# A change to a kernel

A Trainium2 kernel in raw Bass. Each change is traced through the code before it is run; then its result is given, and at the end why.

## The inputs

From the reference program:

~~~python
kernel_name = 'mk_cond_resid_d4_seqx_r4_8ca259'
~~~

The reference program's inputs, by name, type and shape:

~~~text
x: float32 [64, 64, 512]
itok_B_0_3: int32 [64]
itok_B_0_6: int32 [64]
itok_B_0_7: int32 [64]
itok_B_1_198: int32 [64]
L0_cond_W_base: float32 [512, 512]
L0_cond_Wt: float32 [512, 512]
L0_cond_A: float32 [4, 16, 512]
L0_cond_B_w: float32 [4, 512, 16]
L0_cond_Wp: float32 [512, 512]
L0_cond_scaling: float32 [4]
L1_cond_W: float32 [512, 512]
L1_cond_A: float32 [8, 16, 512]
L1_cond_Bm: float32 [8, 512, 16]
L1_cond_scalings: float32 [8]
L2_cond_weights: float32 [8, 64, 64]
L3_cond_weights: float32 [200, 64, 64]
~~~

## The kernel

This version passes the check below. Parts that the changes do not touch are left out, as marked.

~~~python
from contextlib import ExitStack
import concourse.bass as bass
from concourse import mybir
ALU = mybir.AluOpType
ACT = mybir.ActivationFunctionType
F32 = mybir.dt.float32
F32R = mybir.dt.float32r
I32 = mybir.dt.int32
PART = 128
BATCH = 64
SEQ = 64
D = 512
RANK = 16
# ... lines 14 to 17 left out
KC = D // PART
PAIRS = BATCH * SEQ // PART
QUAD = 4
QUADS = PAIRS // QUAD
W3_FIRST = 12
W3_TURN = 4
# ... lines 24 to 26 left out
ZR = 4 * RANK
W2J = E2 * SEQ // PART
def wait(eng, sem, value):
    if not isinstance(value, int) or value > 0:
        eng.wait_ge(sem, value)
def build(nc, x, e0_ids, e1_ids, e2_ids, e3_ids, w_base, w_t, a0, b0, w_p, s0, w1, a1, b1, s1, w2, w3, out):
    ctx = ExitStack()
    with ctx:
        def sb(name, shape, dt=F32, of=ctx):
            return of.enter_context(nc.sbuf_tensor(name, shape, dt))
        def sem(name):
            return ctx.enter_context(nc.semaphore(name))
        v_table = nc.dram_tensor("v_table", [EF * RANK + R1, D], F32, kind="Internal").ap()
        ident = sb("ident", [PART, PART])
        ident2 = sb("ident2", [PART, SEQ])
        blank = sb("blank", [PART, PART])
        owner = sb("owner", [PART, E1])
        ids = sb("ids", [PART, 4, BATCH], I32)
        ids_row = sb("ids_row", [1, 4, BATCH], I32)
        ids_f = sb("ids_f", [1, 4, BATCH], F32R)
        ones_row = sb("ones_row", [1, PART], F32R)
        one = sb("one", [1, PART])
        code_part = sb("code_part", [1, 3, BATCH], I32)
        ef_code = sb("ef_code", [1, PAIRS], I32)
        ef_code2 = sb("ef_code2", [1, PAIRS // 2], I32)
        g_code = sb("g_code", [1, QUADS], I32)
        lane = sb("lane", [PART, PAIRS], I32)
        lane64 = sb("lane64", [PART, PAIRS], I32)
        w3_rows = sb("w3_rows", [PART, PAIRS], I32)
# ... lines 56 to 58 left out
        ef_ids = sb("ef_ids", [PART, 3, BATCH])
        v_rows = sb("v_rows", [PART, 2, QUADS], I32)
        first = ExitStack()
        w1_sb = sb("w1_sb", [PART, KC, KC, PART], of=first)
        wp_sb = sb("wp_sb", [PART, KC, D], of=first)
        first.close()
        g01 = sb("g01", [PART, 2, KC, D], F32R)
        second = ExitStack()
# ... lines 67 to 76 stand in the diff
        yy = [sb(f"yy{u}", [PART, KC, 2, PART], F32R) for u in range(QUAD)]
        wb = sb("wb", [PART, 2, KC, D], F32R)
        g1 = sb("g1", [PART, 2, KC, D], F32R)
        a0_sb = sb("a0_sb", [R0, D])
        a1_sb = sb("a1_sb", [PART, D])
        b0_sb = sb("b0_sb", [PART, E0, KC, RANK])
        b1_sb = sb("b1_sb", [PART, E1, KC, RANK])
        s0_sb = sb("s0_sb", [PART, E0])
        s1_sb = sb("s1_sb", [PART, E1])
        w2_sb = sb("w2_sb", [PART, W2J, SEQ])
        b0_now = sb("b0_now", [PART, KC, E0, RANK])
        b1_by = sb("b1_by", [PART, KC, E1, RANK])
        a0T = sb("a0T", [PART, KC, R0])
        a1T = sb("a1T", [PART, 2, KC, R1], F32R)
        vu = sb("vu", [PART, D])
        v0T = sb("v0T", [PART, KC, 2, R0], F32R)
        gu1T = sb("gu1T", [PART, D])
        v1 = sb("v1", [PART, D])
        cross_sum = sb("cross_sum", [PART, R0])
        cross = sb("cross", [PART, 2, R0])
        v0g1_low = sb("v0g1_low", [R0, D])
        v0g1 = sb("v0g1", [PART, D])
        v_tab = sb("v_tab", [PART, E1 // 2, D])
        u_tab = sb("u_tab", [PART, KC, E0 + E1, RANK])
# ... lines 101 to 118 stand in the diff
        ident2_set = sem("ident2_set")
        ids_in, ids_f_set = sem("ids_in"), sem("ids_f_set")
        ids_spread, ids_set = sem("ids_spread"), sem("ids_set")
        a1_in = sem("a1_in")
        w1_in = [sem(f"w1_in{k}") for k in range(KC)]
        wb_in = [sem(f"wb_in{k}") for k in range(KC)]
        a0_in, wt_in = sem("a0_in"), sem("wt_in")
        wp_in = [sem(f"wp_in{h}") for h in range(2)]
        b0_in, b1_in, w2_in = sem("b0_in"), sem("b1_in"), sem("w2_in")
        w3_in = [sem(f"w3_in{n}") for n in range(3)]
        w3_more = sem("w3_more")
        w1_plus, wb_plus = sem("w1_plus"), sem("wb_plus")
        b_scaled = sem("b_scaled")
        w3_plus = sem("w3_plus")
        setup_ps = sem("setup_ps")
        setup_act = sem("setup_act")
        setup_dve = sem("setup_dve")
        table_out = sem("table_out")
        iota_set, code_step, code_set, rows_set = sem("iota_set"), sem("code_step"), sem("code_set"), sem("rows_set")
        v_rows_set = sem("v_rows_set")
        w2_placed = sem("w2_placed")
        p_done, p_set = sem("p_done"), sem("p_set")
        x_in = [sem(f"x_in{h}") for h in range(2)]
        y_done, yh_set, yl_set = sem("y_done"), sem("yh_set"), sem("yl_set")
        yf_set = sem("yf_set")
        u_placed = sem("u_placed")
        z_done, z_set = sem("z_done"), sem("z_set")
        v_in = sem("v_in")
        v_done = sem("v_done")
        o_done, o_set, o_set_dve = sem("o_done"), sem("o_set"), sem("o_set_dve")
        o_out = [sem(f"o_out{h}") for h in range(2)]
        x_rows = x.rearrange("(n b) s d -> n (b s) d", b=2).rearrange("n p d -> p n d")
        out_rows = out.rearrange("(n b) s d -> n (b s) d", b=2).rearrange("n p d -> p n d")
# ... lines 152 to 158 stand in the diff
                     "g01_0", "g01_1", "g01_2", "g01_3"]
# ... lines 160 to 172 stand in the diff
        def bank_of(name):
            return bank[ORDER[name]]
        block = ctx.enter_context(nc.Block())
        @block.sync
        def _(sp):
# ... lines 178 to 180 left out
            def load_wb(k):
                sp.dma_start(wb_sb[:, k, :], wb_rows[:, k, :]).then_inc(wb_in[k], 16)
            for k in range(KC):
                sp.dma_start(w1_sb[:, k, :, :], w1_rows[:, k, :, :]).then_inc(w1_in[k], 16)
                if k < 2:
                    load_wb(k)
            for h in range(2):
                sp.dma_start(wp_sb[:, 2 * h:2 * h + 2, :], wp_rows[:, 2 * h:2 * h + 2, :]).then_inc(wp_in[h], 16)
            load_wb(2)
            sp.dma_start(a1_sb[:, :], a1.rearrange("f r d -> (f r) d")).then_inc(a1_in, 16)
            sp.dma_start(a0_sb[:, :], a0.rearrange("e r d -> (e r) d")).then_inc(a0_in, 16)
            sp.dma_start(w2_sb[:, :, :], w2.rearrange("e (a j) d -> (e a) j d", j=W2J)).then_inc(w2_in, 16)
            sp.dma_start(s0_sb[:, :], s0.partition_broadcast(PART)).then_inc(b0_in, 16)
            sp.dma_start(b0_sb[:, :, :, :], b0.rearrange("e (p s) r -> p e s r", s=KC)).then_inc(b0_in, 16)
            sp.dma_start(wt_sb[:, :, :], w_t.rearrange("(c p) d -> p c d", p=PART)).then_inc(wt_in, 16)
# ... lines 196 to 207 stand in the diff
                sp.dma_start(out_rows[:, PAIRS - QUAD + u, :], o_sb[:, u, :]).then_inc(o_out[u // 2], 16)
            def store(i, h):
                sp.wait_ge(o_set, 2 * i + h + 1)
# ... lines 211 to 234 stand in the diff
                sp.wait_ge(o_out[h], 16 * (QUADS - 1) + 32)
        @block.gpsimd
        def _(pool):
            nc.gpsimd.memset(ident[:, :], 0.0).then_inc(ones_set, 1)
            nc.gpsimd.iota(lane[:, :], pattern=[[0, PAIRS]], base=0, channel_multiplier=1).then_inc(iota_set, 1)
# ... lines 240 to 243 left out
            nc.gpsimd.affine_select(out=owner[:, :], in_=owner[:, :], compare_op=ALU.is_ge, fill=0.0,
                                    base=0, pattern=[[-RANK, E1]], channel_multiplier=1).then_inc(ones_set, 1)
            pool.wait_ge(ones_set, 3)
            nc.gpsimd.affine_select(out=owner[:, :], in_=owner[:, :], compare_op=ALU.is_ge, fill=0.0,
                                    base=RANK - 1, pattern=[[RANK, E1]], channel_multiplier=-1).then_inc(ident_set, 1)
            def gather_w3(pairs):
                for j in pairs:
                    pool.indirect_dma_start(
                        out=w3_all[:, j, :], out_offset=None, in_=w3_flat,
                        in_offset=bass.IndirectOffsetOnAxis(ap=w3_rows[:, j:j + 1], axis=0)
                    ).then_inc(w3_in[min(j // QUAD, 2)] if j < W3_FIRST else w3_more, 16)
            def fetch_v(i):
                wait(pool, v_done, 2 * QUAD * i)
                for h in range(2):
                    pool.indirect_dma_start(
                        out=v_sel[:, h, :], out_offset=None, in_=v_table,
                        in_offset=bass.IndirectOffsetOnAxis(ap=v_rows[:, h, i:i + 1], axis=0)
                    ).then_inc(v_in, 16)
            def place_u(i, h):
                code = pool.value_load(ef_code2[0:1, bass.ds(QUAD // 2 * i + h, 1)], min_val=0, max_val=(E0 * E1) ** 4 - 1)
                for u in range(2):
                    for b in range(2):
# ... lines 266 to 272 stand in the diff
                pool.wait_ge(wb_in[k], 16)
                blk = wb_sb[:, k, PART * k:PART * k + PART]
                nc.gpsimd.tensor_tensor(blk, blk, ident[:, :], ALU.add).then_inc(wb_plus, 1)
# ... lines 276 to 282 left out
            gather_w3(range(0, 1))
            plus_wb(2)
            gather_w3(range(1, 5))
            plus_wb(3)
# ... lines 287 to 312 stand in the diff
                act.dma_start(ids_row[:, n, :], t.partition_broadcast(1)).then_inc(ids_in, 16)
            def read(name, dst, src):
                act.wait_ge(setup_ps, place[name] + 1)
                nc.scalar.activation(dst, src, ACT.Copy).then_inc(setup_act, 1)
            def high(dst, src):
                nc.scalar.activation(dst, src, ACT.Copy).then_inc(setup_act, 1)
# ... lines 319 to 333 left out
            read("vu", vu[:, :], bank_of("vu"))
# ... lines 335 to 338 left out
                 bank_of("v1").rearrange("p (s n) -> p s n", s=KC))
            act.wait_ge(setup_dve, DVE_DONE["vuT"])
            read("vuT", u_tab[:, :, 0:E0, :].rearrange("p k e r -> p k (e r)"), vuT[:, :, 1, :])
# ... lines 342 to 397 stand in the diff
        @block.vector
        def _(dve):
            def link(ins):
# ... lines 401 to 404 left out
            def find_w3_rows():
                dve.wait_ge(iota_set, 1)
                for b in range(2):
                    half = slice(SEQ * b, SEQ * b + SEQ)
                    link(nc.vector.tensor_scalar(lane64[half, :], lane[half, :], float(-SEQ * b), None, ALU.add))
                    last = nc.vector.scalar_tensor_tensor(
                        out=w3_rows[half, :], in0=ids[half, 3, :].rearrange("p (j b) -> p b j", b=2)[:, b],
                        scalar=float(SEQ), in1=lane64[half, :], op0=ALU.mult, op1=ALU.add)
# ... lines 413 to 415 left out
            def find_row_shift():
# ... lines 417 to 420 left out
                for g in range(4):
                    rows = slice(2 * RANK * g, 2 * RANK * g + 2 * RANK)
                    link(nc.vector.scalar_tensor_tensor(
                        out=row_shift[rows, :], in0=is_e[rows, :], scalar=float(RANK - EF * RANK), in1=lane[rows, 0:1],
# ... lines 425 to 427 left out
            def find_v_rows():
                dve.wait_ge(ids_set, 1)
# ... lines 430 to 434 left out
                for g in range(4):
                    rows = slice(2 * RANK * g, 2 * RANK * g + 2 * RANK)
                    step = 5 - 2 * (g % 2)
                    pick = ef_ids[rows, 2, :].rearrange("p (i c) -> p c i", i=QUADS)[:, g:g + step + 1:step]
                    nc.vector.scalar_tensor_tensor(
                        out=v_rows[rows, :, :], in0=pick, scalar=float(RANK),
                        in1=row_shift[rows, :].unsqueeze(2).to_broadcast([2 * RANK, 2, QUADS]),
                        op0=ALU.mult, op1=ALU.add).then_inc(v_rows_set, 1)
# ... lines 443 to 447 left out
            def read(name, dst, src, in1, op):
                dve.wait_ge(setup_ps, place[name] + 1)
                nc.vector.tensor_tensor(dst, src, in1, op).then_inc(setup_dve, 1)
            def low(dst, src, high, ready):
                dve.wait_ge(setup_act, ACT_DONE[ready])
                nc.vector.tensor_tensor(dst, src, high.bitcast(F32), ALU.subtract).then_inc(setup_dve, 1)
# ... lines 454 to 456 left out
            def low_wb(k):
                if k == 0:
                    dve.wait_ge(setup_dve, DVE_DONE["wb_high_0"])
                    nc.vector.tensor_tensor(wb[:, 1, 0, :], wb_sb[:, 0, :], wb[:, 0, 0, :].bitcast(F32),
                                            ALU.subtract).then_inc(setup_dve, 1)
# ... lines 462 to 467 left out
            nc.vector.tensor_copy(ones_row[:, :], one[:, :]).then_inc(ids_f_set, 1)
            dve.wait_ge(ident_set, 2)
            for b in range(2):
                half = slice(SEQ * b, SEQ * b + SEQ)
# ... lines 472 to 474 left out
            nc.vector.tensor_copy(wb[:, 0, 0, :], wb_sb[:, 0, :]).then_inc(setup_dve, 1)
            low_wb(0)
            low_g1(0)
            dve.wait_ge(ids_in, 64)
            nc.vector.tensor_copy(ids_f[:, :, :], ids_row[:, :, :]).then_inc(ids_f_set, 1)
# ... lines 480 to 486 stand in the diff
            link(nc.vector.scalar_tensor_tensor(out=code_part[:, 0, :], in0=ids_row[:, 1, :], scalar=float(E0),
                                                in1=ids_row[:, 0, :], op0=ALU.mult, op1=ALU.add))
            ef = code_part[:, 0, :].rearrange("p (j b) -> p b j", b=2)
# ... lines 490 to 495 left out
            for to in (code_part[:, 1, 0:BATCH // 2], code_part[:, 2, 0:BATCH // 4], g_code[:, :]):
                two = src.rearrange("p (j b) -> p b j", b=2)
                last = nc.vector.scalar_tensor_tensor(out=to, in0=two[:, 1], scalar=step_of, in1=two[:, 0],
                                                      op0=ALU.mult, op1=ALU.add)
                src, step_of = to, step_of * step_of
                if to.shape[1] > QUADS:
# ... lines 502 to 504 left out
            def copy(name, dst, src):
                dve.wait_ge(setup_ps, place[name] + 1)
                nc.vector.tensor_copy(dst, src).then_inc(setup_dve, 1)
# ... lines 508 to 514 left out
            w2_bank = bank_of("w2T")[0:SEQ, :].rearrange("p (j g a) -> p g a j", j=W2J, g=E2)
            eye = ident[0:SEQ, 0:SEQ].rearrange("p (a j) -> p a j", j=W2J).unsqueeze(1).to_broadcast([SEQ, E2, SEQ // W2J, W2J])
            for b in range(2):
# ... lines 518 to 532 stand in the diff
                    dve.wait_ge(w3_in[i], 16 * QUAD if i < 2 else 16 * (W3_FIRST - 2 * QUAD))
                else:
                    dve.wait_ge(w3_more, 16 * W3_TURN * (i - 2))
                if to is w3_now:
                    wait(dve, p_done, 2 * QUAD * i)
                nc.vector.tensor_tensor(to[:, :, :], w3_all[:, bass.ds(QUAD * i, QUAD), :], ident2[:, :].unsqueeze(1).to_broadcast([PART, QUAD, SEQ]),
                                        ALU.add).then_inc(w3_plus, 1)
            def load_g(i):
                return dve.value_load(g_code[0:1, bass.ds(i, 1)], min_val=0, max_val=E2 ** (2 * QUAD) - 1)
            def place_w2(i, to=w2_sel):
                if to is w2_sel:
                    wait(dve, p_done, 2 * QUAD * i)
                code = load_g(i)
                for u in range(QUAD):
                    for b in range(2):
                        g = (code >> (3 * (2 * u + b))) & (E2 - 1)
                        rows = slice(SEQ * b, SEQ * b + SEQ)
# ... lines 550 to 575 stand in the diff
            place_w2(1, w2_next)
            dve.wait_ge(setup_act, ACT_DONE["v0T"])
            vuT = bank_of("vuT").rearrange("p (k m r) -> p k m r", k=KC, m=2)
# ... lines 579 to 581 left out
            add_w3(0)
            copy("cross", cross_sum[:, :], bank_of("cross")[:, R0:2 * R0])
            dve.wait_ge(setup_dve, DVE_DONE["cross_lows"])
            read("cross", cross_sum[:, :], bank_of("cross")[:, 0:R0], cross_sum[:, :], ALU.add)
            dve.wait_ge(setup_dve, DVE_DONE["cross"])
            nc.vector.tensor_tensor(cross[:, 0, :], cross_sum[:, :], is_e[:, :].to_broadcast([PART, R0]),
                                    ALU.mult).then_inc(setup_dve, 1)
            dve.wait_ge(setup_dve, DVE_DONE["cross_even"])
            nc.vector.tensor_tensor(cross[:, 1, :], cross_sum[:, :], cross[:, 0, :],
                                    ALU.subtract).then_inc(setup_dve, 1)
            add_w3(1, w3_next)
# ... lines 593 to 610 stand in the diff
            turn(QUADS - 1, ahead=False, more=False)
            copy_out(QUADS - 1, 1)
        @block.tensor
        def _(pe):
            def free_bank(name):
                last = None
                for before in list(ORDER)[:place[name]]:
# ... lines 618 to 621 left out
                if last in DVE_DONE:
                    pe.wait_ge(setup_dve, DVE_DONE[last])
            def mm(dst, lhsT, rhs, start, stop):
                return nc.tensor.matmul(dst, lhsT, rhs, start=start, stop=stop)
            def gu1T_part(chunks):
                for k in chunks:
                    for a, b in ((0, 0), (0, 1), (1, 0)):
                        last = mm(bank_of("gu1T"), a1T[:, a, k, :], wb[:, b, k, :],
                                  k == 0 and a == b == 0, k == KC - 1 and a == 1)
                return last
            def flip(name, src, chunks, rows=PART):
                for k in range(chunks):
                    last = nc.tensor.transpose(bank_of(name)[:, rows * k:rows * k + rows],
                                               src[:, PART * k:PART * k + PART], ident[0:rows, 0:rows])
                last.then_inc(setup_ps, 1)
# ... lines 637 to 641 left out
            def g01_high():
                pe.wait_ge(setup_act, ACT_DONE["g1_0"])
                pe.wait_ge(setup_dve, DVE_DONE["wb_high_0"])
                for t in range(KC):
                    g01_part(0, t, ((0, 0),))
            def g01_step(k, blocks=range(KC)):
                pe.wait_ge(setup_dve, max(DVE_DONE[f"g1_{k}"], DVE_DONE[f"wb_low_{k}"]))
                for t in blocks:
                    last = g01_part(k, t, ((0, 1), (1, 0)) if k == 0 else ((0, 0), (0, 1), (1, 0)))
                    if k == KC - 1:
                        last.then_inc(setup_ps, 1)
            def keep_warm(count):
                for _ in range(count):
                    mm(o_ps[3][:, 0:SEQ], blank[:, :], blank[:, 0:SEQ], True, True)
# ... lines 656 to 658 left out
            def flip_w1(k):
# ... lines 660 to 663 left out
                last.then_inc(setup_ps, 1)
            flip_w1(0)
            keep_warm(6)
            g01_high()
# ... lines 668 to 674 stand in the diff
            pe.wait_ge(ids_set, 1)
            flip_w1(3)
            for s in range(KC):
# ... lines 678 to 683 left out
                last.then_inc(setup_ps, 1)
# ... lines 685 to 692 left out
            for n in range(W2J):
                last = nc.tensor.transpose(bank_of("w2T")[0:SEQ, PART * n:PART * n + PART],
                                           w2_sb[:, n, :], ident[:, :])
            last.then_inc(setup_ps, 1)
            g01_step(2)
            free_bank("vu")
            pe.wait_ge(b_scaled, 1)
            pe.wait_ge(setup_dve, DVE_DONE["a0T"])
            pe.wait_ge(setup_act, ACT_DONE["wpT_2"])
            pe.wait_ge(wt_in, 16)
            for s in range(KC):
                mm(bank_of("vu")[0:R0, :], b0_now[:, s, :, :].rearrange("p e r -> p (e r)"), wpT[:, s, :],
                   s == 0, s == KC - 1)
                last = mm(bank_of("vu")[R0:, :], a0T[:, s, :], wt_sb[:, s, :], s == 0, s == KC - 1)
            last.then_inc(setup_ps, 1)
            free_bank("gu1T")
            pe.wait_ge(setup_dve, max(DVE_DONE["a1T"], DVE_DONE["wb_low_1"]))
            gu1T_part(range(0, 2))
            free_bank("vuT")
            pe.wait_ge(setup_act, ACT_DONE["vu"])
            flip("vuT", vu, KC)
            pe.wait_ge(setup_dve, DVE_DONE["wb_low_3"])
            gu1T_part(range(2, KC)).then_inc(setup_ps, 1)
# ... lines 716 to 720 left out
            last.then_inc(setup_ps, 1)
            free_bank("cross")
            pe.wait_ge(setup_dve, DVE_DONE["vuT"])
            for k in range(KC):
                both = (0, v0T[:, k, :, :].rearrange("p h r -> p (h r)"), 2 * R0)
                high = (1, v0T[:, k, 0, :], R0)
                for a, rhs, n in ((high, both) if k == KC - 1 else (both, high)):
                    last = mm(bank_of("cross")[:, 0:n], a1T[:, a, k, :], rhs, k == 0 and a == 0, k == KC - 1 and a == 0)
            last.then_inc(setup_ps, 1)
            free_bank("gu1")
            pe.wait_ge(setup_act, ACT_DONE["gu1T"])
            flip("gu1", gu1T, KC)
# ... lines 733 to 750 stand in the diff
                            to = slice(SEQ * half, SEQ * half + SEQ)
                            col = D // 2 * (u % 2) + SEQ * k
# ... lines 753 to 831 stand in the diff
                both = (0, v0T[:, k, :, :].rearrange("p h r -> p (h r)"), PART)
                high = (1, v0T[:, k, 0, :], R0)
# ... lines 834 to 844 stand in the diff
            for g in range(E1 // 2):
# ... lines 846 to 857 stand in the diff
def kernel(**inputs):
    import numpy as _np
# ... lines 860 to 868 left out
    args.append(nc.dram_tensor("out_dram", (BATCH, SEQ, D), F32, kind="ExternalOutput").ap())
# ... lines 870 to 872 left out
~~~

## The check

Each version is built for the chip and then run in the instruction-level simulator with its race detector on. The run must end, and the outputs must be finite and agree with the reference within bounds. A version can fail by a data race, a semaphore race, a deadlock, NaN or inf, wrong values, a read of memory that it has not written, or a refusal by the build. The simulator fills memory that was never written with NaN and refuses most reads of bytes that still belong to an earlier tile. The race detector takes semaphore waits and drains, with what follows from them, as order. Queue order serves between TensorE's matmuls and transposes, except in the row-tile case below; on another engine it does not order a compute instruction's write after an earlier compute instruction's read, whatever the distance. It also counts as data races, when nothing orders them, two engines on one PSUM bank and 32-partition quadrant, reads included; two matmuls from different row tiles of one tiling mode into one bank and quadrant; and two Pool instructions in which different Q7 cores both read or both write the same 16 partitions, the cores being counted from each operand's start partition. A wait on an engine's compute instruction covers its earlier compute instructions. Most reads of SBUF or PSUM bytes last written under another tensor's name are refused, padding included.

## Change 1, to the kernel above

~~~diff
--- before.py
+++ after.py
@@ -67,10 +67,10 @@
         wb_sb = sb("wb_sb", [PART, KC, D], of=second)
         wt_sb = sb("wt_sb", [PART, KC, D], of=second)
         second.close()
-        u_sel = [sb(f"u_sel{n}", [PART, KC, 2, ZR // 2]) for n in range(2)]
+        u_sel = [sb(f"u_sel{n}", [PART, KC, 2, ZR // 2]) for n in range(QUAD)]
         v_sel = sb("v_sel", [PART, 2, D])
         o_sb = sb("o_sb", [PART, QUAD, D])
-        y_all = [sb(f"y_all{n}", [PART, KC, PART]) for n in range(2)]
+        y_all = [sb(f"y_all{n}", [PART, KC, PART]) for n in range(QUAD)]
         third = ExitStack()
         wpT = sb("wpT", [PART, KC, D], of=third)
         third.close()
@@ -101,18 +101,17 @@
         w2T = sb("w2T", [PART, E2, SEQ])
         w3_all = sb("w3_all", [PART, PAIRS, SEQ])
         p_now = sb("p_now", [PART, QUAD, SEQ])
+        p_next = sb("p_next", [PART, QUAD, SEQ])
         w2_sel = sb("w2_sel", [PART, QUAD, SEQ])
         w3_now = sb("w3_now", [PART, QUAD, SEQ])
         w2_next = sb("w2_next", [PART, QUAD, SEQ])
         w3_next = sb("w3_next", [PART, QUAD, SEQ])
         x_raw = sb("x_raw", [PART, QUAD, D])
         z = sb("z", [PART, 2, SEQ])
-        y_ps = ctx.enter_context(nc.psum_tensor("y_ps", [PART, 2, D], F32))
+        y_ps = ctx.enter_context(nc.psum_tensor("y_ps", [PART, QUAD, D], F32))
         o_ps = [ctx.enter_context(nc.psum_tensor(f"o_ps{n}", [PART, D], F32)) for n in range(QUAD)]
-        z_ps = ctx.enter_context(nc.psum_tensor("z_ps", [PART, D], F32))
-        p_ps = ctx.enter_context(nc.psum_tensor("p_ps", [PART, D], F32))
-        bank = [y_ps[:, 0, :], p_ps[:, :], y_ps[:, 1, :], o_ps[2][:, :],
-                o_ps[0][:, :], o_ps[1][:, :], z_ps[:, :], o_ps[3][:, :]]
+        bank = [y_ps[:, 0, :], y_ps[:, 1, :], y_ps[:, 2, :], o_ps[2][:, :],
+                o_ps[0][:, :], o_ps[1][:, :], y_ps[:, 3, :], o_ps[3][:, :]]
         ones_set = sem("ones_set")
         ident_set = sem("ident_set")
         blank_set = sem("blank_set")
@@ -152,7 +151,7 @@
         w3_flat = w3.rearrange("e c d -> (e c) d")
         ORDER = {"g1_0": 0, "g1_1": 1, "g1_2": 2, "g1_3": 6, "wpT_0": 0, "wpT_1": 1, "wpT_2": 2, "wpT_3": 6,
                  "a1T": 0, "a0T": 2, "w2T": 1, "vu": 6, "vuT": 0, "gu1T": 2, "v1": 1, "cross": 6,
-                 "gu1": 2, "v0g1": 6,
+                 "gu1": 2, "v0g1": 0,
                  "g01_0": 4, "g01_1": 5, "v_0": 1, "v_1": 2, "v_2": 0, "v_3": 6, "g01_2": 3, "g01_3": 7}
         ACT_STEPS = ["g1_0", "g1_1", "wb_high_1", "g1_2", "g1_3", "wpT_0", "wb_high_2", "wpT_2", "a1T", "wb_high_3",
                      "vu", "v0T", "gu1T", "v1", "vuT", "gu1", "v0g1", "v0g1_both",
@@ -160,13 +159,19 @@
         DVE_STEPS = ["wb_high_0", "wb_low_0", "g1_0", "g1_1", "wb_low_1", "g1_2", "g1_3",
                      "wpT_1", "wb_low_2", "wpT_3", "a0T", "a1T", "w2T_0", "w2T", "wb_low_3",
                      "vuT", "cross_lows", "cross", "cross_even", "cross_odd", "v0g1",
-                     "v_3", "v_2", "v_1", "v_0",
+                     "v_1", "v_3", "v_0", "v_2",
                      "g01_0", "g01_1", "g01_2", "g01_3"]
         ACT_DONE = {name: n + 1 for n, name in enumerate(ACT_STEPS)}
         DVE_DONE = {name: n + 1 for n, name in enumerate(DVE_STEPS)}
         place = {name: n for n, name in enumerate(ORDER)}
         def y_of(u):
-            return y_ps[:, :, D // 2 * (u % 2):D // 2 * (u % 2) + D // 2].rearrange("p b (k t) -> p b k t", k=KC)
+            at = D // 2 * (u % 2)
+            return y_ps[:, u // 2 * 2:u // 2 * 2 + 2, at:at + D // 2].rearrange("p b (k t) -> p b k t", k=KC)
+        def p_bank(i):
+            at = D // 2 if isinstance(i, int) and i == 1 else 0
+            return y_ps[:, 1, at:at + QUAD * SEQ]
+        def y_order(u):
+            return (u + 2) % QUAD + 1
         def z_rows(u, b):
             at = SEQ // 2 * (2 * (u % 2) + (b + u // 2) % 2)
             return slice(at, at + SEQ // 2)
@@ -196,12 +201,13 @@
             load_wb(3)
             sp.dma_start(s1_sb[:, :], s1.partition_broadcast(PART)).then_inc(b1_in, 16)
             sp.dma_start(b1_sb[:, :, :, :], b1.rearrange("e (p s) r -> p e s r", s=KC)).then_inc(b1_in, 16)
-            def load(i, h):
-                wait(sp, y_done, QUAD * (i - 1) + 2 * h + 2)
-                sp.dma_start(x_raw[:, 2 * h:2 * h + 2, :],
+            def load(i, h, to=x_raw):
+                if to is x_raw:
+                    wait(sp, y_done, QUAD * (i - 1) + QUAD - 2 * h if not isinstance(i, int) or i > 0 else 0)
+                sp.dma_start(to[:, 2 * h:2 * h + 2, :],
                              x_rows[:, bass.ds(QUAD * i + 2 * h, 2), :]).then_inc(x_in[h], 16)
             def store_last(u):
-                if u == 1:
+                if u % 2 == 1 and u < QUAD - 1:
                     sp.wait_ge(o_set_dve, 2 * (QUADS - 1) + 1)
                 else:
                     sp.wait_ge(o_set, 2 * (QUADS - 1) + (u + 1) // 2 + 1)
@@ -211,24 +217,29 @@
                 sp.wait_ge(o_set_dve, 2 * i + h + 1)
                 sp.dma_start(out_rows[:, bass.ds(QUAD * i + 2 * h, 2), :],
                              o_sb[:, 2 * h:2 * h + 2, :]).then_inc(o_out[h], 16)
-            for h in range(2):
+            for h in (1, 0):
                 load(0, h)
+            sp.wait_ge(setup_ps, place["vu"] + 1)
+            sp.wait_ge(setup_dve, DVE_DONE["wb_low_3"])
+            for h in (1, 0):
+                load(1, h, o_sb)
             sp.wait_ge(setup_act, ACT_DONE["v1"])
             sp.dma_start(v_table[EF * RANK:, :], v1[:, :]).then_inc(table_out, 16)
-            sp.wait_ge(setup_dve, DVE_DONE["v_0"])
+            sp.wait_ge(setup_dve, DVE_DONE["v_2"])
             sp.dma_start(v_table[0:EF * RANK, :].rearrange("(g p) d -> p g d", p=PART), v_tab[:, :, :]).then_inc(table_out, 16)
-            load(1, 0)
-            load(1, 1)
-            load(2, 0)
-            def turn(i, loads=2):
-                for h in range(2):
-                    store(i - 1, h)
-                    if loads > h:
-                        load(i + 1 + h, 1 - h)
+            for h in (1, 0):
+                load(2, h)
+            store(0, 0)
+            def turn(i, more=True):
+                store(i - 1, 1)
+                if more:
+                    for h in (1, 0):
+                        load(i + 2, h)
+                store(i, 0)
             with sp.Fori(1, QUADS - 2) as i:
                 turn(i)
-            turn(QUADS - 2, 1)
-            turn(QUADS - 1, 0)
+            turn(QUADS - 2, more=False)
+            store(QUADS - 2, 1)
             for u in range(QUAD):
                 store_last(u)
             for h in range(2):
@@ -266,7 +277,7 @@
                         at = 5 * (2 * u + b)
                         for part, e in ((0, (code >> at) & (E0 - 1)), (1, ((code >> (at + 2)) & (E1 - 1)) + E0)):
                             nc.gpsimd.tensor_copy(
-                                u_sel[u][:, :, b, RANK * part:RANK * part + RANK],
+                                u_sel[2 * h + u][:, :, b, RANK * part:RANK * part + RANK],
                                 u_tab[:, :, bass.ds(e, 1), :].rearrange("p k a r -> p k (a r)")
                             ).then_inc(u_placed, 1)
             def plus_wb(k):
@@ -287,26 +298,29 @@
             gather_w3(range(5, W3_FIRST - 1))
             pool.wait_ge(code_set, 1)
             pool.wait_ge(setup_act, ACT_DONE["gu1"])
-            place_u(0, 0)
+            for h in range(2):
+                place_u(0, h)
             gather_w3(range(W3_FIRST - 1, W3_FIRST))
-            for i in range(QUADS):
-                pool.wait_ge(z_done, 2 * i + 1)
-                place_u(i, 1)
-                pool.wait_ge(y_done, QUAD * i + 4)
-                if i == 0:
-                    pool.wait_ge(table_out, 32)
-                    pool.wait_ge(v_rows_set, 4)
-                fetch_v(i)
+            def gather_turn(i):
                 first = W3_FIRST + W3_TURN * i
                 if first < PAIRS:
                     wait(pool, w3_more, 16 * W3_TURN * i)
-                    gather_w3(range(first, first + 1))
-                if i < QUADS - 1:
-                    pool.wait_ge(z_done, 2 * i + 2)
-                    place_u(i + 1, 0)
-                    if first < PAIRS:
-                        pool.wait_ge(y_done, QUAD * (i + 1) + 2)
-                        gather_w3(range(first + 1, first + W3_TURN))
+                    gather_w3(range(first, first + W3_TURN))
+            pool.wait_ge(z_done, 1)
+            place_u(1, 0)
+            pool.wait_ge(y_done, 2 * QUAD)
+            pool.wait_ge(table_out, 32)
+            pool.wait_ge(v_rows_set, 4)
+            fetch_v(0)
+            gather_turn(0)
+            place_u(1, 1)
+            fetch_v(1)
+            for i in range(1, QUADS - 1):
+                pool.wait_ge(z_done, i + 1)
+                place_u(i + 1, 0)
+                fetch_v(i + 1)
+                gather_turn(i)
+                place_u(i + 1, 1)
         @block.scalar
         def _(act):
             for n, t in enumerate((e0_ids, e1_ids, e2_ids, e3_ids)):
@@ -342,56 +356,60 @@
             read("gu1", u_tab[:, :, E0:, :].rearrange("p k f r -> p k (f r)"),
                  bank_of("gu1").rearrange("p (k r) -> p k r", k=KC))
             def high_y(i, u):
-                act.wait_ge(yf_set, QUAD * i + u + 1)
+                act.wait_ge(yf_set, QUAD * i + y_order(u))
                 wait(act, o_done, QUAD * (i - 1) + u + 1)
-                nc.scalar.activation(yy[u][:, :, 0, :], y_all[u % 2][:, :, :], ACT.Copy).then_inc(yh_set, 1)
+                nc.scalar.activation(yy[u][:, :, 0, :], y_all[u][:, :, :], ACT.Copy).then_inc(yh_set, 1)
             def copy_p(i):
-                act.wait_ge(p_done, 2 * QUAD * (i + 1))
-                wait(act, y_done, QUAD * i)
-                nc.scalar.activation(p_now[:, :, :], p_ps[:, 0:QUAD * SEQ].rearrange("p (n d) -> p n d", d=SEQ),
+                act.wait_ge(p_done, 2 * QUAD * (i + 1 if not isinstance(i, int) or i > 0 else 2))
+                to = p_next if isinstance(i, int) and i == 1 else p_now
+                if to is p_now:
+                    wait(act, y_done, QUAD * i)
+                nc.scalar.activation(to[:, :, :], p_bank(i).rearrange("p (n d) -> p n d", d=SEQ),
                                      ACT.Copy).then_inc(p_set, 1)
-            def copy_z(i, h):
-                act.wait_ge(z_done, 2 * i + h + 1)
+            def copy_z(i, bank):
+                act.wait_ge(z_done, i + 1)
                 wait(act, v_done, 2 * QUAD * i)
-                nc.scalar.activation(z[:, h, :], z_ps[:, 0:SEQ], ACT.Copy).then_inc(z_set, 1)
-            def copy_out(i, u):
-                act.wait_ge(v_done, 2 * QUAD * (i + 1))
+                nc.scalar.activation(z[:, :, :], bank[:, 0:2 * SEQ].rearrange("p (h t) -> p h t", h=2),
+                                     ACT.Copy).then_inc(z_set, 1)
+            def copy_out(i, u, by=None):
+                if by is None:
+                    act.wait_ge(o_done, QUAD * i + u + 1)
+                else:
+                    act.wait_ge(v_done, by)
                 wait(act, o_out[u // 2], 16 * i)
                 nc.scalar.activation(o_sb[:, u, :], o_ps[u][:, :], ACT.Copy).then_inc(o_set, 1)
-            def turn(i, first=False):
-                if not first:
-                    for u in (0, 2):
-                        copy_out(i - 1, u)
-                copy_z(i, 0)
-                copy_p(i + 1)
-                for u in range(2, QUAD):
-                    high_y(i, u)
-                copy_z(i, 1)
-                for u in range(2):
-                    high_y(i + 1, u)
-            copy_p(0)
+            def turn(i, more=True):
+                if more:
+                    copy_p(i + 1)
+                high_y(i, 3)
+                copy_z(i, o_ps[0] if more else y_ps[:, 0, :])
+                if more:
+                    high_y(i + 1, 0)
+                    copy_out(i, 0)
+                    high_y(i + 1, 1)
+                    copy_out(i, 2)
+                    high_y(i + 1, 2)
+            for i in range(2):
+                copy_p(i)
             read("v0g1", v0g1_low[:, :], bank_of("v0g1")[R0:, :])
             act.wait_ge(setup_dve, DVE_DONE["v0g1"])
             high(v0g1[R0:, :], v0g1[0:R0, :])
-            def read_g01(k):
+            for k in range(KC):
                 read(f"g01_{k}", g01[:, 0, k, :], bank_of(f"g01_{k}"))
-            high_y(0, 0)
-            for k in range(2):
-                read_g01(k)
-            high_y(0, 1)
-            for k in range(2, KC):
-                read_g01(k)
-            turn(0, first=True)
+            for u in range(2):
+                high_y(0, u)
+            copy_z(0, y_ps[:, 0, :])
+            for u in range(2, QUAD):
+                high_y(0, u)
+            for u in range(3):
+                high_y(1, u)
+            for u in (0, 2):
+                copy_out(0, u, by=2 * QUAD)
             with act.Fori(1, QUADS - 1) as i:
                 turn(i)
-            for u in (0, 2):
-                copy_out(QUADS - 2, u)
-            copy_z(QUADS - 1, 0)
-            for u in range(2, QUAD):
-                high_y(QUADS - 1, u)
-            copy_z(QUADS - 1, 1)
-            for u in (0, 2):
-                copy_out(QUADS - 1, u)
+            turn(QUADS - 1, more=False)
+            copy_out(QUADS - 1, 0, by=2 * QUAD * QUADS)
+            copy_out(QUADS - 1, 2)
             act.wait_ge(o_done, PAIRS)
             act.wait_ge(o_out[1], 16 * (QUADS - 1))
             nc.scalar.activation(o_sb[:, QUAD - 1, :], o_ps[QUAD - 1][:, :], ACT.Copy).then_inc(o_set, 1)
@@ -480,7 +498,7 @@
             low_g1(1)
             low_wb(1)
             dve.wait_ge(ids_spread, 1)
-            nc.vector.tensor_copy(ids[:, :, :].rearrange("p n b -> p (n b)"), z_ps[:, 0:4 * BATCH]).then_inc(ids_set, 1)
+            nc.vector.tensor_copy(ids[:, :, :].rearrange("p n b -> p (n b)"), y_ps[:, 3, 0:4 * BATCH]).then_inc(ids_set, 1)
             dve.wait_ge(ids_set, 1)
             find_w3_rows()
             low_g1(2)
@@ -518,15 +536,15 @@
                 read("w2T", w2T[SEQ * b:SEQ * b + SEQ, :, :].rearrange("p g (a j) -> p g a j", j=W2J), w2_bank, eye, ALU.add)
             low_wb(3)
             def copy_y(i, u):
-                dve.wait_ge(y_done, QUAD * i + u // 2 * 2 + 2)
-                wait(dve, z_done, 2 * i + u // 2)
-                wait(dve, yl_set, QUAD * i + u - 1)
-                nc.vector.tensor_copy(y_all[u % 2][:, :, :].rearrange("p k (b t) -> p b k t", b=2),
+                dve.wait_ge(y_done, QUAD * i + (2 if u >= 2 else QUAD))
+                wait(dve, z_done, i)
+                wait(dve, yl_set, QUAD * (i - 1) + u + 1)
+                nc.vector.tensor_copy(y_all[u][:, :, :].rearrange("p k (b t) -> p b k t", b=2),
                                       y_of(u)).then_inc(yf_set, 1)
             def low_y(i, u):
                 dve.wait_ge(yh_set, QUAD * i + u + 1)
                 wait(dve, o_done, QUAD * (i - 1) + u + 1)
-                nc.vector.tensor_tensor(yy[u][:, :, 1, :], y_all[u % 2][:, :, :],
+                nc.vector.tensor_tensor(yy[u][:, :, 1, :], y_all[u][:, :, :],
                                         yy[u][:, :, 0, :].bitcast(F32), ALU.subtract).then_inc(yl_set, 1)
             def add_w3(i, to=w3_now):
                 if isinstance(i, int) and i < 3:
@@ -550,26 +568,27 @@
                         nc.vector.tensor_copy(to[rows, u, :],
                                               w2T[rows, bass.ds(g, 1), :].rearrange("p a c -> p (a c)")
                                               ).then_inc(w2_placed, 1)
-            def copy_out(i, u):
-                dve.wait_ge(v_done, 2 * QUAD * (i + 1))
+            def copy_out(i, u, by=None):
+                if by is None:
+                    dve.wait_ge(o_done, QUAD * i + u + 1)
+                else:
+                    dve.wait_ge(v_done, by)
                 wait(dve, o_out[u // 2], 16 * i)
                 nc.vector.tensor_copy(o_sb[:, u, :], o_ps[u][:, :]).then_inc(o_set_dve, 1)
-            def pass_y(i, h):
-                for u in range(2 * h, 2 * h + 2):
-                    copy_y(i, u)
-                for u in range(2 * h, 2 * h + 2):
-                    low_y(i, u)
-            def turn(i, first=False, ahead=True, more=True):
-                if not first:
-                    for u in (1, 3):
-                        copy_out(i - 1, u)
-                pass_y(i, 1)
+            def turn(i, ahead=True, more=True):
+                copy_out(i - 1, 3)
+                low_y(i, 3)
+                if more:
+                    for u in (2, 3, 0, 1):
+                        copy_y(i + 1, u)
                 if ahead:
                     place_w2(i + 2)
+                    add_w3(i + 2)
                 if more:
-                    pass_y(i + 1, 0)
-                if ahead:
-                    add_w3(i + 2)
+                    low_y(i + 1, 0)
+                    copy_out(i, 1)
+                    low_y(i + 1, 1)
+                    low_y(i + 1, 2)
             dve.wait_ge(setup_dve, DVE_DONE["w2T"])
             dve.wait_ge(code_set, 1)
             place_w2(0)
@@ -593,18 +612,26 @@
             find_v_rows()
             dve.wait_ge(setup_act, ACT_DONE["v0g1"])
             read("v0g1", v0g1[0:R0, :], bank_of("v0g1")[0:R0, :], v0g1_low[:, :], ALU.add)
-            for u in range(2):
-                copy_y(0, u)
-            low_y(0, 0)
             dve.wait_ge(setup_act, ACT_DONE["v0g1_both"])
-            for g in (3, 2, 1, 0):
+            for g in (1, 3, 0, 2):
                 read(f"v_{g}", v_tab[:, g, :], bank_of(f"v_{g}"), v0g1[:, :], ALU.add)
             def low_g01(t):
                 read_low(f"g01_{t}", g01[:, 1, t, :], bank_of(f"g01_{t}"), g01[:, 0, t, :])
-            for k in range(KC):
+            for u in (2, 3, 0, 1):
+                copy_y(0, u)
+            low_g01(0)
+            low_y(0, 0)
+            for k in range(1, KC):
                 low_g01(k)
-            low_y(0, 1)
-            turn(0, first=True)
+            for u in range(1, QUAD):
+                low_y(0, u)
+            for u in (2, 3, 0, 1):
+                copy_y(1, u)
+            place_w2(2)
+            add_w3(2)
+            for u in range(3):
+                low_y(1, u)
+            copy_out(0, 1, by=2 * QUAD)
             with dve.Fori(1, QUADS - 2) as i:
                 turn(i)
             turn(QUADS - 2, ahead=False)
@@ -668,7 +695,7 @@
             flip_w1(1)
             g01_step(0)
             pe.wait_ge(ids_f_set, 2)
-            mm(z_ps[:, 0:4 * BATCH], ones_row[:, :], ids_f[:, :, :].rearrange("p n b -> p (n b)"),
+            mm(y_ps[:, 3, 0:4 * BATCH], ones_row[:, :], ids_f[:, :, :].rearrange("p n b -> p (n b)"),
                True, True).then_inc(ids_spread, 1)
             flip_w1(2)
             g01_step(1)
@@ -733,18 +760,17 @@
             def token_ready(i):
                 pe.wait_ge(w2_placed, 2 * QUAD * (i + 1))
                 pe.wait_ge(w3_plus, i + 1)
-                wait(pe, p_set, i)
             def token_mix(i):
                 w2_of, w3_of = (w2_next, w3_next) if isinstance(i, int) and i == 1 else (w2_sel, w3_now)
                 for u in range(QUAD):
                     for b in range(2):
                         rows = slice(SEQ * b, SEQ * b + SEQ)
-                        mm(p_ps[rows, SEQ * u:SEQ * u + SEQ], w2_of[rows, u, :], w3_of[rows, u, :],
+                        mm(p_bank(i)[rows, SEQ * u:SEQ * u + SEQ], w2_of[rows, u, :], w3_of[rows, u, :],
                            True, True).then_inc(p_done, 1)
             def mix_ready(i, h):
                 pe.wait_ge(x_in[h], 16 * (i + 1))
                 pe.wait_ge(p_set, i + 1)
-            def mix(h):
+            def mix(h, x_of=x_raw, p_of=p_now):
                 for u in range(2 * h, 2 * h + 2):
                     for k in range(KC):
                         for half in range(2):
@@ -753,79 +779,60 @@
                             d = PART * k + SEQ * half
                             for b in range(2):
                                 rows = slice(SEQ * b, SEQ * b + SEQ)
-                                last = mm(y_ps[to, b, col:col + SEQ], x_raw[rows, u, d:d + SEQ], p_now[rows, u, :],
+                                last = mm(y_ps[to, 2 * h + b, col:col + SEQ], x_of[rows, u, d:d + SEQ], p_of[rows, u, :],
                                           True, True)
                     last.then_inc(y_done, 1)
-            def bank_free(i, u):
-                wait(pe, o_set if u % 2 == 0 else o_set_dve, 2 * (i - 1) + u // 2 + 1)
-            def apply(i, u, ready=None, first=False, behind_v=False):
-                if not behind_v:
-                    bank_free(i, u)
+            def apply(i, u, first=False, behind_v=False):
                 pe.wait_ge(yl_set, QUAD * i + u + 1)
                 for k in range(KC):
                     if first:
                         pe.wait_ge(setup_dve, DVE_DONE[f"g01_{k}"])
                     mm(o_ps[u][:, :], yy[u][:, k, 0, :], g01[:, 0, k, :], k == 0 and not behind_v, False)
                     mm(o_ps[u][:, :], yy[u][:, k, 0, :], g01[:, 1, k, :], False, False)
-                    if k == KC - 1 and ready is not None:
-                        ready()
                     last = mm(o_ps[u][:, :], yy[u][:, k, 1, :], g01[:, 0, k, :], False, behind_v and k == KC - 1)
                 last.then_inc(o_done, 1)
-            def close_ready(i, h):
-                pe.wait_ge(z_set, 2 * i + h + 1)
+            def v_ready(i):
+                pe.wait_ge(z_set, i + 1)
                 pe.wait_ge(v_in, 16 * 2 * (i + 1))
-            def close(last=False):
+                wait(pe, o_set, 2 * i)
+                wait(pe, o_set_dve, 2 * i)
+            def add_v(opened):
                 for u in range(QUAD):
-                    opens = last and u == QUAD - 1
                     for b in range(2):
                         rows, to = z_rows(u, b), slice(SEQ * b, SEQ * b + SEQ)
                         mm(o_ps[u][to, :], z[rows, u // 2, :], v_sel[rows, u // 2, :],
-                           opens, not opens).then_inc(v_done, 1)
-            def reduce_ready(i, h):
-                pe.wait_ge(yf_set, QUAD * i + 2 * h + 2)
-                pe.wait_ge(u_placed, 4 * (QUAD * i + 2 * h + 2))
-                wait(pe, z_set, 2 * i + h)
-            def reduce(h):
+                           u >= opened, u < opened).then_inc(v_done, 1)
+            def reduce_ready(i):
+                pe.wait_ge(yf_set, QUAD * i + QUAD)
+                pe.wait_ge(u_placed, 4 * QUAD * (i + 1))
+            def reduce(bank, h, ready=None):
                 for k in range(KC):
+                    if k == KC - 1 and ready is not None:
+                        ready()
                     for u in range(2 * h, 2 * h + 2):
                         for b in range(2):
-                            done = mm(z_ps[z_rows(u, b), 0:SEQ], u_sel[u % 2][:, k, b, :],
-                                      y_all[u % 2][:, k, SEQ * b:SEQ * b + SEQ], k == 0, k == KC - 1)
-                done.then_inc(z_done, 1)
-            def turn(i, first=False, last=False):
-                reduce_ready(i, 0)
-                mix_ready(i, 1)
-                if not last:
-                    token_ready(i + 1)
-                reduce(0)
-                if first:
-                    pe.wait_ge(setup_dve, DVE_DONE["v_1"])
+                            done = mm(bank[z_rows(u, b), SEQ * h:SEQ * h + SEQ], u_sel[u][:, k, b, :],
+                                      y_all[u][:, k, SEQ * b:SEQ * b + SEQ], k == 0, k == KC - 1)
+                return done
+            def turn(i):
+                token_ready(i + 1)
+                reduce_ready(i)
+                for h in range(2):
+                    pe.wait_ge(x_in[h], 16 * (i + 2))
+                pe.wait_ge(o_set, 2 * i - 1)
+                reduce(o_ps[0], 0)
+                token_mix(i + 1)
+                reduce(o_ps[0], 1, lambda: pe.wait_ge(p_set, i + 2)).then_inc(z_done, 1)
                 mix(1)
-                if first:
-                    pe.wait_ge(setup_dve, DVE_DONE["v_0"])
-                if not last:
-                    token_mix(i + 1)
-                apply(i, 0, first=first)
-                apply(i, 1)
-                reduce_ready(i, 1)
-                if not last:
-                    mix_ready(i + 1, 0)
-                reduce(1)
-                if last:
-                    def v_ready():
-                        bank_free(i, QUAD - 1)
-                        close_ready(i, 1)
-                    apply(i, 2, v_ready)
-                    close(last=True)
-                    apply(i, 3, behind_v=True)
-                else:
-                    mix(0)
-                    apply(i, 2)
-                    apply(i, 3, lambda: close_ready(i, 1))
-                    close()
+                mix(0)
+                v_ready(i)
+                add_v(0)
+                for u in range(QUAD):
+                    apply(i, u, behind_v=True)
             pe.wait_ge(setup_act, ACT_DONE["v1"])
-            token_ready(0)
-            token_mix(0)
+            for i in range(2):
+                token_ready(i)
+                token_mix(i)
             free_bank("v0g1")
             pe.wait_ge(setup_dve, DVE_DONE["g1_3"])
             for k in range(KC):
@@ -834,11 +841,9 @@
                 for b, lhsT, n in ((high, both) if k == KC - 1 else (both, high)):
                     last = mm(bank_of("v0g1")[0:n, :], lhsT, g1[:, b, k, :], k == 0 and b == 0, k == KC - 1 and b == 0)
             last.then_inc(setup_ps, 1)
+            g01_step(3, range(0, 2))
             pe.wait_ge(setup_act, ACT_DONE["gu1"])
-            mix_ready(0, 0)
-            mix(0)
-            g01_step(3, range(0, 2))
-            pe.wait_ge(yf_set, 2)
+            pe.wait_ge(p_set, 2)
             pe.wait_ge(setup_dve, DVE_DONE["cross_odd"])
             for g in range(E1 // 2):
                 free_bank(f"v_{g}")
@@ -846,12 +851,38 @@
                 rows = slice(2 * RANK * g, 2 * RANK * g + 2 * RANK)
                 mm(bank_of(f"v_{g}"), cross[rows, :, :].rearrange("p f r -> p (f r)"), v1[rows, :],
                    True, True).then_inc(setup_ps, 1)
-            g01_step(3, range(2, KC))
+            g01_step(3, range(2, 3))
+            mix_ready(0, 1)
             pe.wait_ge(setup_dve, DVE_DONE["v_3"])
-            turn(0, first=True)
+            mix(1)
+            mix_ready(0, 0)
+            pe.wait_ge(setup_dve, DVE_DONE["v_2"])
+            mix(0)
+            g01_step(3, range(3, KC))
+            reduce_ready(0)
+            reduce(y_ps[:, 0, :], 0)
+            reduce(y_ps[:, 0, :], 1).then_inc(z_done, 1)
+            mix_ready(1, 1)
+            mix(1, o_sb, p_next)
+            mix_ready(1, 0)
+            pe.wait_ge(z_set, 1)
+            mix(0, o_sb, p_next)
+            for u in range(3):
+                apply(0, u, first=True)
+            v_ready(0)
+            add_v(3)
+            apply(0, 3, behind_v=True)
             with pe.Fori(1, QUADS - 1) as i:
                 turn(i)
-            turn(QUADS - 1, last=True)
+            reduce_ready(QUADS - 1)
+            reduce(y_ps[:, 0, :], 0)
+            reduce(y_ps[:, 0, :], 1).then_inc(z_done, 1)
+            pe.wait_ge(o_set, 2 * (QUADS - 1))
+            apply(QUADS - 1, 0)
+            v_ready(QUADS - 1)
+            add_v(1)
+            for u in range(1, QUAD):
+                apply(QUADS - 1, u, behind_v=True)
 _INS = ['x', 'itok_B_0_3', 'itok_B_0_6', 'itok_B_0_7', 'itok_B_1_198',
         'L0_cond_W_base', 'L0_cond_Wt', 'L0_cond_A', 'L0_cond_B_w', 'L0_cond_Wp', 'L0_cond_scaling',
         'L1_cond_W', 'L1_cond_A', 'L1_cond_Bm', 'L1_cond_scalings', 'L2_cond_weights', 'L3_cond_weights']
~~~

### Trace

**Step 1. Hunks in order.**
- Buffers: `u_sel` and `y_all` go from 2 to 4 tensors each, and `p_next` is new.
- PSUM: `y_ps` takes 4 banks, `z_ps` and `p_ps` go, `bank` is remapped, and `v0g1` moves to index 0.
- `DVE_STEPS` orders the reads v_1, v_3, v_0, v_2. `y_of`, `p_bank` and `y_order` are new or changed.
- SP: `load` takes a `to`. Loads of group 1 go into `o_sb` early, and loads and stores are reordered.
- Pool: `u_sel[2 * h + u]`, a new prologue and loop, and `gather_turn`.
- ACT: `copy_p`, `copy_z` (one per group), `copy_out` and `turn`.
- DVE: the ids read moves to `y_ps[:, 3]`; `copy_y`, `low_y`, `copy_out` and `turn` change.
- PE: `token_mix`, `mix`, `apply`, `add_v`, `reduce`, the prologue, `turn` and the tail.

**Step 2. Space and aliasing.** `wb_sb` takes offsets 0..8192 of the region and `wt_sb` 8192..16384. The new layout is `u_sel` 0..4096, `v_sel` 4096..8192, `o_sb` 8192..16384, `y_all` 16384..24576, with `wpT` after it. Growth is 2048 + 4096 + 1024 bytes. The visible sum is near 164 KB, far below the usable amount. `o_sb` coincides with `wt_sb`. Its only printed reader is the `vu` matmul, and SP waits `setup_ps, place["vu"] + 1` before writing there. `u_sel` lies over `wb_sb`. Pool waits for ACT `gu1`, which follows the PE `gu1T` work, which waited for `wb_low_3`. PSUM is 4 + 4 banks, exactly eight.

**Step 3. Setup banks.** `token_mix(0)` fills y1 columns 0..255 and `token_mix(1)` columns 256..511. Does ACT read y1 while PE still writes it? Both `copy_p(0)` and `copy_p(1)` wait for `p_done` 16, which is the end of both mixes. `v_0` then enters y1 behind `pe.wait_ge(p_set, 2)`. `v_2` shares y0 with `v0g1`, which `free_bank` covers (part of its lines is left out). `mix(1)` writes y2 and y3 after DVE `v_3`, which also covers `v_1`. `mix(0)` writes y0 and y1 after `v_2`, which also covers `v_0`. The `setup_ps` order g01_0, g01_1, v_0..v_3, g01_2, g01_3 matches `ORDER`.

**Step 4. Row tiles and accumulation.** In `mix`, b selects the row half and also the bank `2 * h + b`, so two row tiles never meet in one bank. `reduce` has K=128 and M=32, with four groups in four quadrants per h. h=0 ends before h=1 starts in `reduce`, so the later clearing of bits harms nothing finished. In `add_v`, b=0 and b=1 go to different quadrants. Behind `add_v(0)` the `apply` calls never start a group, so they add. In `add_v(3)` and `add_v(1)` the start flag falls only on the banks not yet opened.

**Step 5. Group 0 and group 1 on PE.** The first reduce waits `yf_set` 4 and `u_placed` 16 (4 per u). It writes y0, which DVE has left. ACT reads y0 at `z_done` 1. Could `mix(0, o_sb, p_next)` collide with that read? `pe.wait_ge(z_set, 1)` stands before it. `apply(0, 0..2)` waits for each `g01_k` read. `copy_out(0, u, by=8)` overwrites `o_sb` only at `v_done` 8, after the PE reads of `o_sb`.

**Step 6. The x loads.** The prologue issues `load(0, 1)` and `load(0, 0)`, each adding 16 to `x_in[h]`. Then SP waits `setup_ps` for `vu` and `setup_dve` for `wb_low_3`, and issues `load(1, 1, o_sb)` and `load(1, 0, o_sb)`, which add 16 to the same two semaphores. Is the landing of `load(0, h)` ordered before the issue of `load(1, h)`? Formerly `load(1, h)` waited on `y_done`, which PE raises only after `mix_ready(0, h)` saw `x_in[h]` at 16. Now `if to is x_raw:` skips that wait. Neither `vu` nor `wb_low_3` depends on `x_in`; in the printed lines only `mix_ready` and the PE `turn` wait on it. PE later does `pe.wait_ge(x_in[h], 16 * (i + 1))` with i=0, a wait for 16. Two transfers of 16 may be in flight by then.

The Trainium skill's DMA page says that completion is not FIFO per issuing engine. It adds that two DMAs in flight on one semaphore can satisfy a wait with the later one's partial increments while the earlier has not fully landed. So the 16 at `mix_ready(0, 1)` and at `mix_ready(0, 0)` can be met by increments of `load(1, h)`, and PE may read `x_raw` early. Nothing printed closes this. The passing code keeps other streams clean: `wait(pool, w3_more, 16 * W3_TURN * i)` stands before each new batch.

**Step 7. Later loads.** `load(2, 1)` waits `y_done` 6 and `load(2, 0)` waits 8. PE has then passed `x_in` 32, so those are ordered. In the loop at i=1, `load(3, 1)` waits 10, after `x_in` 48. At i=5, `load(7, h)` waits 26 and 28. Only the pair 0/1 overlaps.

**Step 8. Middle trips.** Turn i=1 on PE needs `w2_placed` 24, `w3_plus` 3, `yf_set` 8, `u_placed` 32, `x_in` 48 and `o_set` 1. DVE has done `place_w2(2)`, `add_w3(2)` and `copy_y(1, *)`. `token_mix(2)` fills y1, ACT copies it at `p_done` 24 and `y_done` 8, and the mixes follow at `p_set` 3. `v_ready(1)` needs `o_set` 2, `o_set_dve` 2 and `v_in` 64. DVE's `copy_out(0, 3)` comes at `o_done` 4, already reached, and Pool's `fetch_v(1)` at `v_done` 8. `high_y(2, 0)` needs `yf_set` 11 and `o_done` 5, both reachable. SP's `store(0, 1)` needs 2 and 2, and `store(1, 0)` needs 3 and 3. No cycle appears. `w3_more` climbs 64 per `gather_turn` for i=0..4, reaching 320, which `add_w3(7)` asks for.

**Step 9. Tail.** `o_set_dve` reaches 15 and `store_last(1)` asks 15. `store_last(0)`, `(2)` and `(3)` ask 15, 16 and 17 of `o_set`, which gets 14 + 3. `v_done` 64 is the total for `by`. The last `reduce` goes to y0 after `yf_set` 32. These counts agree.

**Step 10. Weighing.** The counts, banks and aliases hold throughout. The one open place is `x_in[h]`: two unordered DMAs feed an intermediate wait for 16, in every schedule where `load(1, h)` is issued before that wait is passed. The likely first report is a semaphore race on `x_in`; the dependent unordered read of `x_raw` ranks second. The remaining doubt is whether the detector treats two DMAs of one queue as ordered.

Verdict before the run: it fails with a semaphore race (chance of passing: 23 in 100).

### Result

The version failed with a semaphore race.

~~~text
SemaphoreRace: PE (I-3167) waits for semaphore $145 x_in1 >= 16, which can be met by SP (I-70) (incremented it to 16) and also by SP (I-74) (incremented it to 32): on hardware the wait may pass after either.
~~~

## Trying a fix

Step 6 found this fault. PE's wait for `x_in1` at 16 is `mix_ready(0, 1)`; SP (I-70) is `load(0, 1)` and SP (I-74) is `load(1, 1, o_sb)`, unordered behind it. `x_in[0]` has the same slip, so each early load needs its own predecessor's 16 first.

~~~diff
--- before.py
+++ after.py
@@ -223,4 +223,5 @@
             sp.wait_ge(setup_dve, DVE_DONE["wb_low_3"])
             for h in (1, 0):
+                sp.wait_ge(x_in[h], 16)
                 load(1, h, o_sb)
             sp.wait_ge(setup_act, ACT_DONE["v1"])
~~~

SP now issues each load of group 1 only after `x_in[h]` shows the full 16 of group 0, so its increments come after those that PE counts. `load(0, h)` waits for nothing, so no cycle arises, and totals stay 32 before group 2, whose loads wait for `y_done` 6 and 8. Buffers and banks are untouched. The remaining risk is a second fault that the semaphore race hid, in the reordered banks or the early use of `o_sb`. Chance of passing: 86 in 100.

The patched version passed the check.

The run confirms that one wait for 16 on `x_in[h]` ahead of each load into `o_sb` removes the semaphore race and leaves no fault that the check reports; the patched version was not run on a chip. The patch cures the fault. It gives up having both groups' loads of one half in flight together. A semaphore of its own for group 1, with PE's waits recounted, would be another place to mend.

## Why change 1 failed

The deciding rule is on the Trainium skill's DMA page: two DMAs in flight on one semaphore can fill a wait with the later one's partial increments, seen on trn2 as stale partitions. An increment that a wait did not count is safe when it is ordered after that wait, or after the increments that the wait counted. Before the change the `y_done` wait in `load` gave the first of these. A chip could therefore read `x_raw` early. Such a run is not shown (not run).

The trace in hindsight. Step 6 decided it, and its account holds. The result settles the doubt in step 10: the increments of these two DMAs on one queue are not taken as ordered. Step 3 rested partly on left-out lines of `free_bank`. The early read of `x_raw` that step 10 ranked second is no separate fault: it goes away in the patched version, where the 16 that PE waits for can come only from group 0.

To carry over. When a DMA prefetch is moved ahead of the wait that used to follow the consumer's progress, check whether its semaphore still has an unpassed lower wait. If it has, and the moved transfer is not ordered after the increments that this wait counts, both transfers can meet it.
